# A change to a kernel

A Trainium2 kernel in raw Bass. Each change is traced through the code before it is run; then its result is given, and at the end why.

## The inputs

From the reference program:

~~~python
kernel_name = 'mk_seq_preln_d2_jaxref_r8_7f4aa4'
~~~

The reference program's inputs, by name, type and shape:

~~~text
L0_attn_inputs: float32 [2, 1024, 128]
L0_attn_W_qkv: float32 [128, 4096]
L0_attn_W_out: float32 [2048, 128]
L0_ffn_w_gate: int32 [384, 128]
L0_ffn_w_up: int32 [384, 128]
L0_ffn_w_down: int32 [128, 384]
L1_attn_Wq: float32 [128, 1024]
L1_attn_Wk: float32 [128, 1024]
L1_attn_Wv: float32 [128, 1024]
L1_attn_Wo: float32 [1024, 128]
L1_attn_bo: float32 [128]
L1_ffn_gate_w: float32 [8, 128]
L1_ffn_w1: float32 [8, 128, 128]
L1_ffn_b1: float32 [8, 128]
L1_ffn_w2: float32 [8, 128, 128]
L1_ffn_b2: float32 [8, 128]
~~~

## The kernel

This version passes the check below. Parts that the changes do not touch are left out, as marked.

~~~python
import numpy as np
import concourse.bass as bass
from concourse import mybir
from contextlib import ExitStack
F32 = mybir.dt.float32
F32R = mybir.dt.float32r
I32 = mybir.dt.int32
ALU = mybir.AluOpType
ACT = mybir.ActivationFunctionType
AX = mybir.AxisListType
P = 128
C = 128
BATCH = 2
SEQ = 1024
TOK = BATCH * SEQ
NT = TOK // P
QT = SEQ // P
D = 64
KVH = 16
FH = 384
E = 8
LAG = 3
CAP = int(1.25 * TOK / E)
EPS = 1e-5
MASKED = -1e34
LANES = 4
def alibi_slopes(n):
    base = 2.0 ** (-2.0 ** (-(np.log2(n) - 3)))
    return (base ** np.arange(1, n + 1, dtype=np.float32)).astype(np.float32)
class Core:
    def __init__(self, nc, ctx):
        self.nc = nc
        def sb(name, shape, dt=F32):
            return ctx.enter_context(nc.sbuf_tensor(name, shape, dt))
        def ps(name, cols):
            return ctx.enter_context(nc.psum_tensor(name, [P, cols], F32))
# ... lines 37 to 42 left out
        self.O = ps("O", 512)
        self.PJ = ps("PJ", 512)
def wait_apart(eng, sem, value, passed):
    wait(eng, sem, value)
    if not isinstance(value, int):
        eng.sem_inc(passed, 1)
def wait(eng, sem, value):
    if isinstance(value, int) and value <= 0:
        return
    eng.wait_ge(sem, value)
class Norm:
    def __init__(self, core, ctx, name, exact):
        nc = core.nc
        self.core, self.exact = core, exact
        def sb(n, shape, dt=F32):
            return ctx.enter_context(nc.sbuf_tensor(f"{name}_{n}", shape, dt))
        def sem(n):
            return ctx.enter_context(nc.semaphore(f"{name}_{n}"))
# ... lines 61 to 76 left out
    STEPS = NT // LANES
    def vector(self, dve, hi=None, lo=None):
        nc, x = self.core.nc, self.core.x
        n = [0]
        def then(ins):
            n[0] += 1
            ins.then_inc(self.dve_done, 1)
            dve.wait_ge(self.dve_done, n[0])
        def wide(ap):
            return ap.unsqueeze(2).broadcast_to([P, LANES, C])
        for g in range(self.STEPS):
            s = slice(g * LANES, (g + 1) * LANES)
            then(nc.vector.reduce_sum(self.mean[:, s], x[:, s, :], axis=AX.X))
            then(nc.vector.tensor_scalar(self.mean[:, s], self.mean[:, s], 1.0 / C, None, ALU.mult))
            then(nc.vector.tensor_tensor(self.xn[:, s, :], x[:, s, :], wide(self.mean[:, s]), ALU.subtract))
            then(nc.vector.tensor_tensor(self.sq[:], self.xn[:, s, :], self.xn[:, s, :], ALU.mult))
            then(nc.vector.reduce_sum(self.var[:, s], self.sq[:], axis=AX.X))
            nc.vector.tensor_scalar(self.var[:, s], self.var[:, s], 1.0 / C, EPS, ALU.mult, ALU.add)\
                .then_inc(self.var_ready, 1)
        for g in range(self.STEPS):
            s = slice(g * LANES, (g + 1) * LANES)
            dve.wait_ge(self.std_ready, g + 1)
            then(nc.vector.reciprocal(self.rstd[:, s], self.std[:, s]))
            then(nc.vector.tensor_tensor(self.tmp[:, s], self.rstd[:, s], self.rstd[:, s], ALU.mult))
            then(nc.vector.tensor_tensor(self.tmp[:, s], self.tmp[:, s], self.var[:, s], ALU.mult))
            then(nc.vector.tensor_scalar(self.tmp[:, s], self.tmp[:, s], -0.5, 1.5, ALU.mult, ALU.add))
            then(nc.vector.tensor_tensor(self.rstd[:, s], self.rstd[:, s], self.tmp[:, s], ALU.mult))
            nc.vector.tensor_tensor(self.xn[:, s, :], self.xn[:, s, :], wide(self.rstd[:, s]), ALU.mult)\
                .then_inc(self.xn_ready, 1)
        if not self.exact:
            for g in range(self.STEPS):
                cols = slice(g * 512, (g + 1) * 512)
                dve.wait_ge(self.rounded, g + 1)
                nc.vector.tensor_tensor(lo[:, cols], self.core.TP[g % 2][:], hi[:, cols].bitcast(F32),
                                        ALU.subtract).then_inc(self.split, 1)
    def scalar(self, act, hi=None):
        nc = self.core.nc
        for g in range(self.STEPS):
            s = slice(g * LANES, (g + 1) * LANES)
            act.wait_ge(self.var_ready, g + 1)
            nc.scalar.activation(self.std[:, s], self.var[:, s], ACT.Sqrt).then_inc(self.std_ready, 1)
        for g in range(self.STEPS):
            act.wait_ge(self.turned, g + 1)
            out = self.xT if self.exact else hi
            nc.scalar.activation(out[:, g * 512:(g + 1) * 512], self.core.TP[g % 2][:], ACT.Copy)\
                .then_inc(self.rounded, 1)
    def tensor(self, pe):
        nc = self.core.nc
        for g in range(self.STEPS):
            pe.wait_ge(self.xn_ready, g + 1)
            if g >= 2:
                pe.wait_ge(self.rounded if self.exact else self.split, g - 1)
            for n in range(LANES):
                last = nc.tensor.transpose(self.core.TP[g % 2][:, n * P:(n + 1) * P],
                                           self.xn[:, g * LANES + n, :], self.core.ident[:])
            last.then_inc(self.turned, 1)
class Attention:
    def __init__(self, core, ctx, name, nq, w_q, w_k, w_out, slopes):
        nc = core.nc
        self.core, self.nq, self.name = core, nq, name
        self.w_q, self.w_k, self.w_out = w_q, w_k, w_out
        self.alibi = slopes is not None
        self.n = 2 * nq * QT
        self.groups = self.n // 4
        self.chunks = 12 * self.n // QT
        self.parts = 1 + nq
        self.proj = 2 * self.parts
        self.weights_step = self.n // 2 - 2
        def sb(n, shape, dt=F32):
            return ctx.enter_context(nc.sbuf_tensor(f"{name}_{n}", shape, dt))
        def sem(n):
            return ctx.enter_context(nc.semaphore(f"{name}_{n}"))
        self.xh = sb("xh", [P, TOK], F32R)
        self.xl = sb("xl", [P, TOK], F32R)
        self.V = sb("V", [P, NT, KVH * D])
        if self.alibi:
            self.rel = sb("rel", [P, SEQ])
            self.slopes = sb("slopes", [P, nq * KVH])
            self.slope = sb("slope", [P, nq])
        self.bias = [sb(f"bias{h}", [P, SEQ]) for h in range(nq if self.alibi else 1)]
    def loop_memory(self, ctx):
        nc, name, nq = self.core.nc, self.name, self.nq
        def sb(n, shape, dt=F32):
            return ctx.enter_context(nc.sbuf_tensor(f"{name}_{n}", shape, dt))
        def sem(n):
            return ctx.enter_context(nc.semaphore(f"{name}_{n}"))
        self.raw_qk = sb("raw_qk", [P, self.parts, D])
        self.raw_out = sb("raw_out", [P, nq, C])
        self.w_proj = sb("w_proj", [P, self.parts, 2, 2, D], F32R)
        self.w_o = sb("w_o", [P, nq, C])
        self.KH = [sb(f"KH{b}", [P, SEQ], F32R) for b in range(2)]
        self.KL = [sb(f"KL{b}", [P, SEQ], F32R) for b in range(2)]
        self.Q = [[sb(f"Q{b}{h}", [P, SEQ], F32R) for h in range(nq)] for b in range(2)]
        self.VS = [sb(f"VS{b}", [P, QT, 2, D], F32R) for b in range(2)]
        self.prob = [sb(f"prob{i}", [P, SEQ]) for i in range(4)]
        self.neg_max = sb("neg_max", [P, 4])
        self.row_sum = sb("row_sum", [P, 16])
        self.recip = sb("recip", [P, 16])
        self.PH = [sb(f"PH{g}", [P, 4 * (g + 1), 512], F32R) for g in range(2)]
        self.PL = [sb(f"PL{g}", [P, 4 * (g + 1), 512], F32R) for g in range(2)]
# ... lines 177 to 189 left out
        self.pj_done = sem("pj_done")
        self.pj_hi = sem("pj_hi")
        self.pj_lo = sem("pj_lo")
        self.scored = sem("scored")
# ... lines 194 to 198 left out
        self.valued = sem("valued")
        self.o_copied = sem("o_copied")
        self.out_done = sem("out_done")
        self.recip_done = sem("recip_done")
        self.added = sem("added")
    def place(self, s):
        s %= self.n
        return s // (self.nq * QT), (s // QT) % self.nq, s % QT
    def first_chunk(self, s):
        t = s % QT
        return (s // QT) * 12 + (t if t < 4 else 4 + 2 * (t - 4))
    def score_banks(self, s):
        first = self.first_chunk(s) % 4
        return self.core.scores[:, first * 512:first * 512 + (s % QT + 1) * P]
    def scores_free(self, s):
        users = [k for k in range(s - 4, s)
                 if {c % 4 for c in range(self.first_chunk(k), self.end_chunk(k))}
                 & {c % 4 for c in range(self.first_chunk(s), self.end_chunk(s))}]
        return max(users) + 1
    def end_chunk(self, s):
        return self.first_chunk(s) + (1 if s % QT < 4 else 2)
    def at(self, i, per_turn, count):
        return i * per_turn + count
    def projections(self, s, last):
        half = self.n // 2
        phase, k = s // half, s % half
        if s >= self.n or (phase == 1 and last):
            return None
        at = {2: ([0, 2, 6, 8, 10, 13], [2, 4, 6, 8, 10, 13]), 1: ([0, 2, 3, 5], [1, 2, 4, 6])}[self.nq][phase]
        return (1 - phase, at.index(k)) if k in at else None
    def steps(self, first, last):
        for s in range(self.n + (LAG + 5 if last else 0)):
            def live(k):
                return k < self.n and (k >= 0 or not first)
            yield s, live
    def part_of(self, b, m):
        part, cols = m // 2, slice((m % 2) * 512, (m % 2) * 512 + 512)
        return part, cols
    def sync(self, sp):
        w_q, w_k, w_out, nq = self.w_q, self.w_k, self.w_out, self.nq
        def load(j):
            if not isinstance(j, int) or j > 0:
                sp.wait_ge(self.w_lo, j)
            sp.dma_start(self.raw_qk[:, 0, :], w_k[:, bass.ds(j * D, D)]).then_inc(self.qk_loaded, 16)
            sp.dma_start(self.raw_qk[:, 1:1 + nq, :],
                         w_q[:, bass.ds(j * (nq * D), nq * D)].rearrange("c (h d) -> c h d", d=D))\
                .then_inc(self.qk_loaded, 16)
            if not isinstance(j, int) or j > 0:
                sp.wait_ge(self.w_o_ready, j)
            rows = w_out[bass.ds(j * (nq * D), nq * D), :].rearrange("(h d) c -> d h c", d=D)
            for half in range(2):
                sp.dma_start(self.raw_out[half * D:(half + 1) * D, :, :], rows)\
                    .then_inc(self.out_loaded, 16)
        load(0)
        with sp.Fori(1, KVH) as j:
            load(j)
    def gpsimd(self, pool):
        nc, n, nq = self.core.nc, self.n, self.nq
        PJ = 2 * self.proj
        def w_lo(j, before):
            wait(pool, *before)
            wait(pool, self.w_hi, j + 1)
            wait(pool, self.qk_loaded, (j + 1) * 32)
            for twice in range(2):
                last = nc.gpsimd.tensor_tensor(self.w_proj[:, :, 1, twice, :], self.raw_qk[:],
                                               self.w_proj[:, :, 0, twice, :].bitcast(F32), ALU.subtract)
            last.then_inc(self.w_lo, 1)
            return self.w_lo, j + 1
        def v_lo(j, b, count, before):
            wait(pool, *before)
            wait(pool, self.v_hi, count)
            nc.gpsimd.tensor_tensor(self.VS[b][:, :, 1, :], self.V[:, b * QT:(b + 1) * QT, bass.ds(j * D, D)],
                                    self.VS[b][:, :, 0, :].bitcast(F32), ALU.subtract).then_inc(self.v_lo, 1)
            return self.v_lo, count
        def w_o(j, freed, before):
            wait(pool, *before)
            wait(pool, self.out_loaded, (j + 1) * 32)
            wait_apart(pool, self.out_done, freed, self.pool_passed)
            nc.gpsimd.tensor_copy(self.w_o[:], self.raw_out[:]).then_inc(self.w_o_ready, 1)
            return self.w_o_ready, j + 1
        def bias(j, h, freed, count, before):
            wait(pool, *before)
            wait_apart(pool, self.maxed, freed, self.pool_passed)
            nc.gpsimd.tensor_copy(self.slope[:, h:h + 1], self.slopes[:, bass.ds(j * nq + h, 1)])\
                .then_inc(self.slope_ready, 1)
            wait_apart(pool, self.slope_ready, count, self.pool_passed)
            nc.gpsimd.tensor_scalar(self.bias[h][:], self.rel[:], self.slope[:, h:h + 1], None, ALU.mult)\
                .then_inc(self.bias_ready, 1)
            return self.bias_ready, count
        def project_lo(b, m, event, before):
            part, cols = self.part_of(b, m)
            wait(pool, *before)
            wait(pool, self.pj_hi, event + 1)
            if part == 0:
                hi, lo, rows = self.KH[b][:, cols], self.KL[b][:, cols], slice(0, P)
            else:
                hi = lo = self.Q[b][part - 1][D:P, cols]
                rows = slice(D, P)
            nc.gpsimd.tensor_tensor(lo, self.pj_copy[m % 2][rows, :], hi.bitcast(F32), ALU.subtract)\
                .then_inc(self.pj_lo, 1)
            return self.pj_lo, event + 1
        def turn(i, last, before):
            for s in range(n):
                if pj := self.projections(s, last):
                    phase = s // (n // 2)
                    before = project_lo(*pj, self.at(i, PJ, self.proj * (1 + phase) + pj[1]), before)
                if s == 1 and nq == 2:
                    before = bias(i, 1, self.at(i, n, 0), self.at(i, nq, 2), before)
                if s == 5:
                    before = w_o(i, self.at(i, self.groups, 0), before)
                if s == 6:
                    before = v_lo(i, 1, self.at(i, 2, 2), before)
                if last:
                    continue
                if s == self.weights_step:
                    before = w_lo(i + 1, before)
                if s == n // 2 + 6:
                    before = v_lo(i + 1, 0, self.at(i, 2, 3), before)
                if self.alibi and s == n - (nq - 1) * QT + 2:
                    before = bias(i + 1, 0, self.at(i, n, n - (nq - 1) * QT), self.at(i, nq, nq + 1), before)
        before = w_lo(0, (self.w_lo, 0))
        before = v_lo(0, 0, 1, before)
        if self.alibi:
            before = bias(0, 0, 0, 1, before)
        for m in range(self.proj):
            before = project_lo(0, m, m, before)
        turn(0, False, before)
        def end_of_turn(i):
            return (self.bias_ready, self.at(i, nq, 1)) if self.alibi else (self.v_lo, self.at(i, 2, 1))
        with pool.Fori(1, KVH - 1) as i:
            turn(i, False, end_of_turn(i))
        turn(KVH - 1, True, end_of_turn(KVH - 1))
    def scalar(self, act):
        nc, n, nq = self.core.nc, self.n, self.nq
        G, CH, PJ = self.groups, self.chunks, 2 * self.proj
        def w_hi(j, freed):
            wait(act, self.qk_loaded, (j + 1) * 32)
            wait(act, self.pj_done, freed)
            for twice in range(2):
                last = nc.scalar.activation(self.w_proj[:, :, 0, twice, :], self.raw_qk[:], ACT.Copy)
            last.then_inc(self.w_hi, 1)
        def v_hi(j, b, freed):
            wait(act, self.valued, freed)
            nc.scalar.activation(self.VS[b][:, :, 0, :], self.V[:, b * QT:(b + 1) * QT, bass.ds(j * D, D)],
                                 ACT.Copy).then_inc(self.v_hi, 1)
        def project_hi(b, m, event, freed):
            part, cols = self.part_of(b, m)
            wait(act, self.pj_done, event + 1)
            wait(act, self.scored, freed)
            out = self.KH[b] if part == 0 else self.Q[b][part - 1]
            nc.scalar.activation(out[:, cols], self.core.PJ[:], ACT.Copy)
            wait(act, self.pj_lo, event - 1)
            rows = slice(0, P) if part == 0 else slice(D, P)
            nc.scalar.activation(self.pj_copy[m % 2][rows, :], self.core.PJ[rows, :], ACT.Copy).then_inc(self.pj_hi, 1)
        def round_probs(i, e, c):
            b, h, t = self.place(e)
            g = t // 4
            wait(act, self.turned, self.at(i, CH, c + 1))
            if t % 4 == 0:
                wait(act, self.valued, self.at(i, G, e // 4 - 1))
            k0 = 4 * (c - self.first_chunk(e))
            nk = min(4, t + 1 - k0)
            nc.scalar.activation(self.PH[g][:, k0:k0 + nk, (t % 4) * P:(t % 4 + 1) * P],
                                 self.core.TP[c % 2][:, 0:nk * P].rearrange("p (k q) -> p k q", q=P),
                                 ACT.Copy).then_inc(self.p_hi, 1)
        def turn(i, first, last):
            for s, live in self.steps(first, last):
                if live(s - LAG):
                    round_probs(i, s - LAG, self.first_chunk(s - LAG))
                e = s - LAG - 4
                if e % 4 == 3 and live(e):
                    q = e // 4
                    wait(act, self.valued, self.at(i, G, q + 1))
                    wait(act, self.out_done, self.at(i, G, q - 1))
                    nc.scalar.activation(self.o_sb[q % 2][:], self.core.O[:], ACT.Copy).then_inc(self.o_copied, 1)
                e = s - 1
                if live(e):
                    b, h, t = self.place(e)
                    nk = (t + 1) * P
                    wait(act, self.maxed, self.at(i, n, e + 1))
                    nc.scalar.activation(self.prob[e % 4][:, 0:nk], self.prob[e % 4][:, 0:nk], ACT.Exp,
                                         bias=self.neg_max[:, e % 4:e % 4 + 1], scale=-1.0,
                                         accum_out=self.row_sum[:, e % 16:e % 16 + 1]).then_inc(self.exped, 1)
                if live(s - LAG):
                    for c in range(self.first_chunk(s - LAG) + 1, self.end_chunk(s - LAG)):
                        round_probs(i, s - LAG, c)
                if pj := self.projections(s, last):
                    phase = s // (n // 2)
                    project_hi(*pj, self.at(i, PJ, self.proj * (1 + phase) + pj[1]),
                               self.at(i, n, phase * (n // 2)))
                if s == 6:
                    v_hi(i, 1, self.at(i, G, 0))
                if s == self.weights_step and not last:
                    w_hi(i + 1, self.at(i, PJ, 2 * self.proj))
                if s == n // 2 + 6 and not last:
                    v_hi(i + 1, 0, self.at(i, G, G // 2))
        w_hi(0, 0)
        v_hi(0, 0, 0)
        for m in range(self.proj):
            project_hi(0, m, m, 0)
        turn(0, True, False)
# ... lines 400 to 402 left out
    def vector(self, dve):
        nc, n, nq = self.core.nc, self.n, self.nq
        G, CH, PJ = self.groups, self.chunks, 2 * self.proj
        def rest_of_probs(i, e, c):
            b, h, t = self.place(e)
            g = t // 4
            wait(dve, self.p_hi, self.at(i, CH, c + 1))
            k0 = 4 * (c - self.first_chunk(e))
            nk = min(4, t + 1 - k0)
            cols = slice((t % 4) * P, (t % 4 + 1) * P)
            nc.vector.tensor_tensor(self.PL[g][:, k0:k0 + nk, cols],
                                    self.core.TP[c % 2][:, 0:nk * P].rearrange("p (k q) -> p k q", q=P),
                                    self.PH[g][:, k0:k0 + nk, cols].bitcast(F32), ALU.subtract).then_inc(self.p_lo, 1)
        def turn(i, first, last):
            for s, live in self.steps(first, last):
                if live(s - LAG):
                    rest_of_probs(i, s - LAG, self.first_chunk(s - LAG))
                if s < n:
                    b, h, t = self.place(s)
                    nk = (t + 1) * P
                    if self.alibi and t == 0 and b == 0:
                        wait(dve, self.bias_ready, self.at(i, nq, h + 1))
                    wait(dve, self.turned, self.at(i, CH, self.end_chunk(s - 4)))
                    wait_apart(dve, self.scored, self.at(i, n, s + 1), self.passed)
                    nc.vector.tensor_tensor_reduce(
                        out=self.prob[s % 4][:, 0:nk], in0=self.score_banks(s),
                        in1=self.bias[h if self.alibi else 0][:, SEQ - nk:SEQ], scale=-1.0 / 8, scalar=3e38,
                        op0=ALU.add, op1=ALU.min, accum_out=self.neg_max[:, s % 4:s % 4 + 1]).then_inc(self.maxed, 1)
                if live(s - LAG):
                    for c in range(self.first_chunk(s - LAG) + 1, self.end_chunk(s - LAG)):
                        rest_of_probs(i, s - LAG, c)
                e = s - LAG - 5
                if e % 4 == 3 and live(e):
                    q = e // 4
                    b, h, t = self.place(e)
                    r = 4 * (q % 4)
                    wait(dve, self.exped, self.at(i, n, e + 1))
                    nc.vector.reciprocal(self.recip[:, r:r + 4], self.row_sum[:, r:r + 4]).then_inc(self.recip_done, 1)
                    wait(dve, self.recip_done, self.at(i, G, q + 1))
                    wait(dve, self.out_done, self.at(i, G, q + 1))
                    wait(dve, self.added, self.at(i, G, q))
                    for k in range(4):
                        x = self.core.x[:, b * QT + t - 3 + k, :]
                        last_add = nc.vector.scalar_tensor_tensor(
                            out=x, in0=self.core.O[:, k * C:(k + 1) * C], scalar=self.recip[:, r + k:r + k + 1],
                            in1=x, op0=ALU.mult, op1=ALU.add)
                    last_add.then_inc(self.added, 1)
        turn(0, True, False)
        with dve.Fori(1, KVH - 1) as i:
            turn(i, False, False)
        turn(KVH - 1, False, True)
    def tensor(self, pe):
        nc, n, nq = self.core.nc, self.n, self.nq
        G, CH, PJ = self.groups, self.chunks, 2 * self.proj
        def project(b, m, event, weights):
            part, cols = self.part_of(b, m)
            tok = slice(b * SEQ + cols.start, b * SEQ + cols.stop)
            if m == 0:
                wait(pe, self.w_lo, weights)
            wait(pe, self.pj_hi, event)
            w = [self.w_proj[:, part, k, :, :].rearrange("c a d -> c (a d)") for k in range(2)]
            nc.tensor.matmul(self.core.PJ[:], w[0], self.xh[:, tok], start=True, stop=False)
            nc.tensor.matmul(self.core.PJ[:], w[1], self.xh[:, tok], start=False, stop=False)
            nc.tensor.matmul(self.core.PJ[:], w[0], self.xl[:, tok], start=False, stop=True)\
                .then_inc(self.pj_done, 1)
        def turn_probs(i, e, c):
            b, h, t = self.place(e)
            wait(pe, self.exped, self.at(i, n, e + 1))
            wait(pe, self.p_lo, self.at(i, CH, c - 1))
            k0 = 4 * (c - self.first_chunk(e))
            for k in range(k0, min(k0 + 4, t + 1)):
                mm = nc.tensor.transpose(self.core.TP[c % 2][:, (k - k0) * P:(k - k0 + 1) * P],
                                         self.prob[e % 4][:, k * P:(k + 1) * P], self.core.ident[:])
            mm.then_inc(self.turned, 1)
        def turn(i, first, last):
            for s, live in self.steps(first, last):
                if live(s - LAG):
                    turn_probs(i, s - LAG, self.first_chunk(s - LAG))
                if s < n:
                    b, h, t = self.place(s)
                    if s % (n // 2) == 0:
                        wait(pe, self.pj_lo, self.at(i, PJ, self.proj * (1 + b)))
                    wait(pe, self.maxed, self.at(i, n, self.scores_free(s)))
                    q = self.Q[b][h][:, t * P:(t + 1) * P]
                    for k0 in range(0, (t + 1) * P, 512):
                        k1 = min(k0 + 512, (t + 1) * P)
                        out = self.score_banks(s)[:, k0:k1]
                        nc.tensor.matmul(out, q, self.KH[b][:, k0:k1], start=True, stop=False)
                        mm = nc.tensor.matmul(out, q, self.KL[b][:, k0:k1], start=False, stop=True)
                    mm.then_inc(self.scored, 1)
                for piece in range(2):
                    e = s - LAG - 2 - piece
                    if e % 4 != 3 or not live(e):
                        continue
                    b, h, t = self.place(e)
                    g, q = t // 4, e // 4
                    if piece == 0:
                        wait(pe, self.p_lo, self.at(i, CH, self.end_chunk(e)))
                        wait(pe, self.added, self.at(i, G, q))
                        if e % (n // 2) == 3:
                            wait(pe, self.v_lo, self.at(i, 2, 2 * (e // n) + 1 + b))
                    half = (t + 1) // 2
                    for k in range(piece * half, (piece + 1) * half):
                        lo = max(0, k - 4 * g) * P
                        v = self.VS[b][:, k, :, :].rearrange("k a d -> k (a d)")
                        nc.tensor.matmul(self.core.O[:, lo:512], v, self.PH[g][:, k, lo:512],
                                         start=(k == 0), stop=False)
                        mm = nc.tensor.matmul(self.core.O[:, lo:512], v, self.PL[g][:, k, lo:512],
                                              start=False, stop=(k == t))
                    if piece == 1:
                        mm.then_inc(self.valued, 1)
                if pj := self.projections(s, last):
                    phase = s // (n // 2)
                    project(*pj, self.at(i, PJ, self.proj * (1 + phase) + pj[1]), self.at(i, 1, 1 + phase))
                if live(s - LAG):
                    for c in range(self.first_chunk(s - LAG) + 1, self.end_chunk(s - LAG)):
                        turn_probs(i, s - LAG, c)
                e = s - LAG - 4
                if e % 4 == 3 and live(e):
                    b, h, t = self.place(e)
                    q = e // 4
                    wait(pe, self.o_copied, self.at(i, G, q + 1))
                    if e == 3:
                        wait(pe, self.w_o_ready, self.at(i, 1, 1))
                    for k in range(4):
                        mm = nc.tensor.matmul(self.core.O[:, k * C:(k + 1) * C],
                                              self.o_sb[q % 2][:, k * P:(k + 1) * P], self.w_o[:, h, :],
                                              start=True, stop=True)
                    mm.then_inc(self.out_done, 1)
        for m in range(self.proj):
            project(0, m, m, 1)
        turn(0, True, False)
        with pe.Fori(1, KVH - 1) as i:
            turn(i, False, False)
        turn(KVH - 1, False, True)
def attention_layer(core, name, nq, w_q, w_k, w_v, w_out, slopes, x_in=None, bo=None):
    nc = core.nc
    with ExitStack() as ctx:
        att = Attention(core, ctx, name, nq, w_q, w_k, w_out, slopes)
        with ExitStack() as c1:
            norm = Norm(core, c1, name + "_norm", exact=False)
            wv = c1.enter_context(nc.sbuf_tensor(f"{name}_wv", [P, KVH * D], F32))
            wvh = c1.enter_context(nc.sbuf_tensor(f"{name}_wvh", [P, KVH * D], F32R))
            wvl = c1.enter_context(nc.sbuf_tensor(f"{name}_wvl", [P, KVH * D], F32R))
            bo_row = c1.enter_context(nc.sbuf_tensor(f"{name}_bo", [1, C], F32))
            def sem(n):
                return c1.enter_context(nc.semaphore(f"{name}_{n}"))
            x_loaded, wv_loaded, bo_loaded = sem("x_loaded"), sem("wv_loaded"), sem("bo_loaded")
            wv_hi, wv_lo, const_ready, const_step = sem("wv_hi"), sem("wv_lo"), sem("const_ready"), sem("const_step")
            v_done, v_act, v_dve = sem("v_done"), sem("v_act"), sem("v_dve")
            bo_wide = sem("bo_wide")
            block = c1.enter_context(nc.Block())
            @block.sync
            def _(sp):
                if x_in is not None:
                    for g in range(4):
                        sp.dma_start(core.x[:, 4 * g:4 * g + 4, :],
                                     x_in[4 * g * P:4 * (g + 1) * P, :].rearrange("(n p) c -> p n c", p=P))\
                            .then_inc(x_loaded, 16)
                sp.dma_start(wv[:], w_v).then_inc(wv_loaded, 16)
                if bo is not None:
                    sp.dma_start(bo_row[:], bo.rearrange("(a c) -> a c", a=1)).then_inc(bo_loaded, 16)
            @block.gpsimd
            def _(pool):
                if x_in is not None:
                    nc.gpsimd.memset(core.ident[:], 0.0).then_inc(const_step, 1)
                    nc.gpsimd.memset(core.ones_row[:], 1.0).then_inc(const_step, 1)
                    pool.wait_ge(const_step, 2)
                    nc.gpsimd.affine_select(out=core.ident[:], in_=core.ident[:], compare_op=ALU.not_equal,
                                            fill=1.0, base=0, pattern=[[-1, P]], channel_multiplier=1)\
                        .then_inc(const_ready, 1)
                table = att.rel if att.alibi else att.bias[0]
                if att.alibi:
                    for h in range(att.nq * KVH):
                        nc.gpsimd.memset(att.slopes[:, h:h + 1], float(slopes[h]))
                    nc.gpsimd.iota(table[:], pattern=[[8, SEQ]], base=-8 * (SEQ - P), channel_multiplier=-8,
                                   allow_small_or_imprecise_dtypes=True).then_inc(const_step, 1)
                else:
                    nc.gpsimd.memset(table[:], 0.0).then_inc(const_step, 1)
                pool.wait_ge(const_step, 3 if x_in is not None else 1)
                nc.gpsimd.affine_select(out=table[:], in_=table[:], compare_op=ALU.is_ge, fill=MASKED,
                                        base=SEQ - P, pattern=[[-1, SEQ]], channel_multiplier=1)
            @block.vector
            def _(dve):
                if x_in is not None:
                    dve.wait_ge(x_loaded, 64)
                norm.vector(dve, att.xh, att.xl)
                dve.wait_ge(wv_hi, 1)
                nc.vector.tensor_tensor(wvl[:], wv[:], wvh[:].bitcast(F32), ALU.subtract).then_inc(wv_lo, 1)
                for t in range(NT):
                    dve.wait_ge(v_done, t + 1)
                    nc.vector.tensor_copy(att.V[:, t, 512:1024], core.S[t % 2][:, 512:1024]).then_inc(v_dve, 1)
                if bo is not None:
                    dve.wait_ge(bo_wide, 1)
                    nc.vector.tensor_tensor(core.x[:], core.x[:],
                                            core.PJ[:, 0:C].unsqueeze(1).broadcast_to([P, NT, C]), ALU.add)
            @block.scalar
            def _(act):
                norm.scalar(act, att.xh)
                act.wait_ge(wv_loaded, 16)
                nc.scalar.activation(wvh[:], wv[:], ACT.Copy).then_inc(wv_hi, 1)
                for t in range(NT):
                    act.wait_ge(v_done, t + 1)
                    nc.scalar.activation(att.V[:, t, 0:512], core.S[t % 2][:, 0:512], ACT.Copy).then_inc(v_act, 1)
            @block.tensor
            def _(pe):
# ... lines 609 to 617 left out
                for t in range(NT):
# ... lines 619 to 622 left out
                    for half in range(2):
# ... lines 624 to 627 left out
                        mm = nc.tensor.matmul(out, xl, wvh[:, cols], start=False, stop=True)
                    mm.then_inc(v_done, 1)
        with ExitStack() as c2:
            att.loop_memory(c2)
            block = c2.enter_context(nc.Block())
            @block.sync
            def _(sp):
                att.sync(sp)
            @block.gpsimd
            def _(pool):
                att.gpsimd(pool)
            @block.scalar
            def _(act):
                att.scalar(act)
            @block.vector
            def _(dve):
                att.vector(dve)
            @block.tensor
            def _(pe):
                att.tensor(pe)
def feed_forward(core, w_gate, w_up, w_down):
    nc = core.nc
    NF = FH // P
    SCALE = float(np.float32(1.0 / 127.0))
    with ExitStack() as ctx:
        norm = Norm(core, ctx, "ffn_norm", exact=True)
        def sb(n, shape, dt=F32):
            return ctx.enter_context(nc.sbuf_tensor(f"ffn_{n}", shape, dt))
        def sem(n):
            return ctx.enter_context(nc.semaphore(f"ffn_{n}"))
# ... lines 658 to 664 left out
        downed, added = sem("downed"), sem("added")
        block = ctx.enter_context(nc.Block())
        @block.sync
        def _(sp):
            for k, w in enumerate((w_gate, w_up)):
                sp.dma_start(w_int[k][:], w.rearrange("(n f) c -> f n c", f=P)).then_inc(loaded, 16)
            sp.dma_start(w_int[2][:], w_down.rearrange("c (n f) -> c n f", f=P)).then_inc(loaded, 16)
        @block.gpsimd
        def _(pool):
            pool.wait_ge(loaded, 48)
            for k in range(3):
                nc.gpsimd.tensor_scalar(w_f[k][:], w_int[k][:], SCALE, None, ALU.mult).then_inc(dequant, 1)
        @block.tensor
        def _(pe):
            for k in range(3):
                pe.wait_ge(dequant, k + 1)
                for n in range(NF):
                    mm = nc.tensor.transpose(core.S[k % 2][:, (512 * (k // 2)) + n * P:(512 * (k // 2)) + (n + 1) * P],
                                             w_f[k][:, n, :], core.ident[:])
                mm.then_inc(turned, 1)
            norm.tensor(pe)
            pe.wait_ge(copied, 3)
            def down(c):
                pe.wait_ge(hidden, NF * (c + 1))
                if c >= 1:
                    pe.wait_ge(added, c)
                for k in range(4):
                    for f in range(NF):
                        mm = nc.tensor.matmul(core.O[:, k * C:(k + 1) * C], h[c % 2][:, f, k * P:(k + 1) * P],
                                              w_T[2][:, f, :], start=(f == 0), stop=(f == NF - 1))
                mm.then_inc(downed, 1)
            for c in range(4):
                pe.wait_ge(norm.rounded, c + 1)
# ... lines 698 to 711 left out
        def _(act):
            for k in range(3):
                act.wait_ge(turned, k + 1)
                o = 512 * (k // 2)
                nc.scalar.activation(w_T[k][:], core.S[k % 2][:, o:o + FH].rearrange("p (n c) -> p n c", c=P),
                                     ACT.Copy).then_inc(copied, 1)
            norm.scalar(act)
            for u in range(4 * NF):
                act.wait_ge(gated, u + 1)
                if u >= 2:
                    act.wait_ge(hidden, u - 1)
                nc.scalar.activation(silu[u % 2][:], core.S[u % 2][:, 0:512], ACT.Silu).then_inc(silued, 1)
        @block.vector
        def _(dve):
            norm.vector(dve)
            def add(c):
                dve.wait_ge(downed, c + 1)
                x = core.x[:, 4 * c:4 * c + 4, :]
                nc.vector.tensor_tensor(x, core.O[:].rearrange("p (n c) -> p n c", c=C), x, ALU.add)\
                    .then_inc(added, 1)
            for c in range(4):
                for f in range(NF):
# ... lines 734 to 738 left out
                    nc.vector.tensor_tensor(h[c % 2][:, f, :], core.S[u % 2][:, 512:1024], silu[u % 2][:],
                                            ALU.mult).then_inc(hidden, 1)
                if c >= 1:
                    add(c - 1)
            add(3)
def mixture(core, gate_w, w1, b1, w2, b2):
    nc = core.nc
    with ExitStack() as ctx:
        norm = Norm(core, ctx, "moe_norm", exact=True)
        def sb(n, shape, dt=F32):
            return ctx.enter_context(nc.sbuf_tensor(f"moe_{n}", shape, dt))
        factor = sb("factor", [P, NT, E])
        any_kept = sb("any_kept", [1, 1], I32)
        with ExitStack() as c1:
            def sb1(n, shape, dt=F32):
                return c1.enter_context(nc.sbuf_tensor(f"gate_{n}", shape, dt))
            def sem(n):
                return c1.enter_context(nc.semaphore(f"gate_{n}"))
# ... lines 757 to 768 left out
            def _(sp):
                sp.dma_start(gw[:], gate_w).then_inc(loaded, 16)
            @block.gpsimd
            def _(pool):
                nc.gpsimd.memset(ones[:], 1.0).then_inc(consts, 1)
                nc.gpsimd.iota(order[:], pattern=[[-1, E]], base=E, channel_multiplier=0,
                               allow_small_or_imprecise_dtypes=True).then_inc(consts, 1)
            @block.tensor
            def _(pe):
                pe.wait_ge(loaded, 16)
                nc.tensor.transpose(core.PJ[:, 0:E], gw[:], core.ident[0:E, 0:E]).then_inc(gw_turned, 1)
                norm.tensor(pe)
                pe.wait_ge(gw_copied, 1)
                pe.wait_ge(norm.rounded, norm.STEPS)
                for t in range(NT):
                    mm = nc.tensor.matmul(core.PJ[:, t * E:(t + 1) * E], norm.xT[:, t * P:(t + 1) * P], gwT[:],
                                          start=True, stop=True)
                mm.then_inc(logits_done, 1)
                pe.wait_ge(consts, 2)
                pe.wait_ge(counted, 1)
                nc.tensor.matmul(core.O[:, 0:E], ones[:], count[:], start=True, stop=True).then_inc(summed, 1)
            @block.scalar
            def _(act):
                act.wait_ge(gw_turned, 1)
                nc.scalar.activation(gwT[:], core.PJ[:, 0:E], ACT.Copy).then_inc(gw_copied, 1)
                norm.scalar(act)
                act.wait_ge(shifted, 1)
                nc.scalar.activation(probs[:], left[:], ACT.Exp).then_inc(exped, 1)
# ... lines 797 to 800 left out
                def then(ins):
                    n[0] += 1
                    ins.then_inc(dve_done, 1)
                    dve.wait_ge(dve_done, n[0])
                def by_row(ap):
                    return ap.unsqueeze(2).broadcast_to([P, NT, E])
                def by_expert(ap):
                    return ap.unsqueeze(1).broadcast_to([P, NT, E])
# ... lines 809 to 817 left out
                def top(p, out):
                    then(nc.vector.reduce_max(most[:], p[:], AX.X))
                    then(nc.vector.tensor_tensor(score[:], p[:], by_row(most[:]), ALU.is_equal))
                    then(nc.vector.tensor_tensor(score[:], score[:], by_expert(order[:]), ALU.mult))
                    then(nc.vector.reduce_max(most[:], score[:], AX.X))
                    then(nc.vector.tensor_tensor(out[:], score[:], by_row(most[:]), ALU.is_equal))
# ... lines 824 to 835 left out
def experts(core, xT, factor, any_kept, w1, b1, w2, b2):
    nc = core.nc
    CH = 4
    with ExitStack() as ctx:
        def sb(n, shape, dt=F32):
            return ctx.enter_context(nc.sbuf_tensor(f"exp_{n}", shape, dt))
        def sem(n):
            return ctx.enter_context(nc.semaphore(f"exp_{n}"))
# ... lines 844 to 848 left out
        upped, silued, downed, added = sem("upped"), sem("silued"), sem("downed"), sem("added")
# ... lines 850 to 855 left out
                def load(e):
                    wait(sp, downed, e * CH)
                    one = bass.ds(e, 1)
                    sp.dma_start(w[0][:], w1[one, :, :].rearrange("e f c -> (e f) c")).then_inc(loaded, 16)
                    sp.dma_start(w[1][:], w2[one, :, :].rearrange("e g f -> (e g) f")).then_inc(loaded, 16)
                    sp.dma_start(b1_col[:], b1[one, :].rearrange("e f -> f e")).then_inc(loaded, 16)
                    sp.dma_start(b2_row[:], b2[one, :]).then_inc(loaded, 16)
# ... lines 863 to 866 left out
        def _(pe):
            kept = pe.value_load(any_kept[0:1, 0:1], min_val=0, max_val=1)
            with pe.If(kept > 0):
                def expert(e):
                    wait(pe, loaded, (e + 1) * 64)
                    for k in range(2):
                        mm = nc.tensor.transpose(core.TP[k][:, 0:P], w[k][:], core.ident[:])
                    mm.then_inc(turned, 1)
                    wait(pe, copied, e + 1)
                    def down(c):
                        wait(pe, silued, e * CH + (c + 1))
                        wait(pe, added, e * CH + (c - 1))
                        for k in range(4):
                            out = out_bank[c % 2][:, k * P:(k + 1) * P]
                            nc.tensor.matmul(out, h[c % 2][:, k * P:(k + 1) * P], wT[1][:], start=True, stop=False)
                            mm = nc.tensor.matmul(out, core.ones_row[:], b2_row[:], start=False, stop=True)
                        mm.then_inc(downed, 1)
                    for c in range(CH):
                        wait(pe, silued, e * CH + (c - 1))
# ... lines 886 to 894 left out
        def _(act):
            kept = act.value_load(any_kept[0:1, 0:1], min_val=0, max_val=1)
            with act.If(kept > 0):
                def expert(e):
                    wait(act, turned, e + 1)
                    wait(act, downed, e * CH)
                    for k in range(2):
                        last = nc.scalar.activation(wT[k][:], core.TP[k][:, 0:P], ACT.Copy)
                    last.then_inc(copied, 1)
                    for c in range(CH):
                        wait(act, upped, e * CH + (c + 1))
                        wait(act, downed, e * CH + (c - 1))
                        nc.scalar.activation(h[c % 2][:], core.S[c % 2][:, 0:512], ACT.Silu, bias=b1_col[:, 0:1])\
                            .then_inc(silued, 1)
# ... lines 909 to 912 left out
        def _(dve):
            kept = dve.value_load(any_kept[0:1, 0:1], min_val=0, max_val=1)
            with dve.If(kept > 0):
                def expert(e):
                    for c in range(CH):
                        wait(dve, downed, e * CH + (c + 1))
                        wait(dve, added, e * CH + c)
                        for k in range(4):
                            t = 4 * c + k
                            last = nc.vector.scalar_tensor_tensor(
                                out=core.x[:, t, :], in0=out_bank[c % 2][:, k * P:(k + 1) * P],
                                scalar=factor[:, t, bass.ds(e, 1)], in1=core.x[:, t, :], op0=ALU.mult, op1=ALU.add)
                        last.then_inc(added, 1)
                expert(0)
                with dve.Fori(1, E) as e:
                    expert(e)
def store(core, out):
    nc = core.nc
    with nc.semaphore("stored") as stored, nc.Block() as block:
        @block.sync
        def _(sp):
            sp.dma_start(out.rearrange("(n p) c -> p n c", p=P), core.x[:]).then_inc(stored, 16)
            sp.wait_ge(stored, 16)
def program(nc, inputs, out):
    with ExitStack() as ctx:
        core = Core(nc, ctx)
# ... lines 939 to 949 left out
_INS = ['L0_attn_inputs', 'L0_attn_W_qkv', 'L0_attn_W_out', 'L0_ffn_w_gate', 'L0_ffn_w_up', 'L0_ffn_w_down',
        'L1_attn_Wq', 'L1_attn_Wk', 'L1_attn_Wv', 'L1_attn_Wo', 'L1_attn_bo',
        'L1_ffn_gate_w', 'L1_ffn_w1', 'L1_ffn_b1', 'L1_ffn_w2', 'L1_ffn_b2']
def kernel(**inputs):
# ... lines 954 to 958 left out
    for name in _INS:
        a = np.ascontiguousarray(inputs[name])
        arrays[name] = a
        aps[name] = nc.dram_tensor(name, a.shape, mybir.dt.from_np(a.dtype), kind="ExternalInput").ap()
    out = nc.dram_tensor("out", (BATCH, SEQ, C), F32, kind="ExternalOutput").ap()
# ... lines 964 to 967 left out
~~~

## The check

Each version is built for the chip and then run in the instruction-level simulator with its race detector on. The run must end, and the outputs must be finite and agree with the reference within bounds. A version can fail by a data race, a semaphore race, a deadlock, NaN or inf, wrong values, a read of memory that it has not written, or a refusal by the build. The simulator fills memory that was never written with NaN and refuses most reads of bytes that still belong to an earlier tile.

## Change 1, to the kernel above

~~~diff
--- before.py
+++ after.py
@@ -141,6 +141,8 @@
         self.chunks = 12 * self.n // QT
         self.parts = 1 + nq
         self.proj = 2 * self.parts
+        self.when = {2: ([0, 3, 5, 8, 11, 13], [3, 4, 7, 9, 11, 13]),
+                     1: ([0, 1, 3, 5], [1, 3, 4, 5])}[nq]
         self.weights_step = self.n // 2 - 2
         def sb(n, shape, dt=F32):
             return ctx.enter_context(nc.sbuf_tensor(f"{name}_{n}", shape, dt))
@@ -224,8 +226,14 @@
         phase, k = s // half, s % half
         if s >= self.n or (phase == 1 and last):
             return None
-        at = {2: ([0, 2, 6, 8, 10, 13], [2, 4, 6, 8, 10, 13]), 1: ([0, 2, 3, 5], [1, 2, 4, 6])}[self.nq][phase]
+        at = self.when[phase]
         return (1 - phase, at.index(k)) if k in at else None
+    def projected(self, s, last):
+        half = self.n // 2
+        steps = list(self.when[0]) + ([] if last else [half + k for k in self.when[1]])
+        return self.proj + sum(k <= s for k in steps)
+    def outputs(self, s):
+        return (s - LAG - 4) // 4
     def steps(self, first, last):
         for s in range(self.n + (LAG + 5 if last else 0)):
             def live(k):
@@ -282,7 +290,8 @@
             nc.gpsimd.tensor_copy(self.slope[:, h:h + 1], self.slopes[:, bass.ds(j * nq + h, 1)])\
                 .then_inc(self.slope_ready, 1)
             wait_apart(pool, self.slope_ready, count, self.pool_passed)
-            nc.gpsimd.tensor_scalar(self.bias[h][:], self.rel[:], self.slope[:, h:h + 1], None, ALU.mult)\
+            nc.gpsimd.tensor_tensor(self.bias[h][:], self.rel[:],
+                                    self.slope[:, h:h + 1].broadcast_to([P, SEQ]), ALU.mult)\
                 .then_inc(self.bias_ready, 1)
             return self.bias_ready, count
         def project_lo(b, m, event, before):
@@ -444,7 +453,7 @@
                     for k in range(4):
                         x = self.core.x[:, b * QT + t - 3 + k, :]
                         last_add = nc.vector.scalar_tensor_tensor(
-                            out=x, in0=self.core.O[:, k * C:(k + 1) * C], scalar=self.recip[:, r + k:r + k + 1],
+                            out=x, in0=self.core.PJ[:, k * C:(k + 1) * C], scalar=self.recip[:, r + k:r + k + 1],
                             in1=x, op0=ALU.mult, op1=ALU.add)
                     last_add.then_inc(self.added, 1)
         turn(0, True, False)
@@ -454,12 +463,13 @@
     def tensor(self, pe):
         nc, n, nq = self.core.nc, self.n, self.nq
         G, CH, PJ = self.groups, self.chunks, 2 * self.proj
-        def project(b, m, event, weights):
+        def project(b, m, event, weights, outputs):
             part, cols = self.part_of(b, m)
             tok = slice(b * SEQ + cols.start, b * SEQ + cols.stop)
             if m == 0:
                 wait(pe, self.w_lo, weights)
             wait(pe, self.pj_hi, event)
+            wait(pe, self.added, outputs)
             w = [self.w_proj[:, part, k, :, :].rearrange("c a d -> c (a d)") for k in range(2)]
             nc.tensor.matmul(self.core.PJ[:], w[0], self.xh[:, tok], start=True, stop=False)
             nc.tensor.matmul(self.core.PJ[:], w[1], self.xh[:, tok], start=False, stop=False)
@@ -498,7 +508,7 @@
                     g, q = t // 4, e // 4
                     if piece == 0:
                         wait(pe, self.p_lo, self.at(i, CH, self.end_chunk(e)))
-                        wait(pe, self.added, self.at(i, G, q))
+                        wait(pe, self.o_copied, self.at(i, G, q))
                         if e % (n // 2) == 3:
                             wait(pe, self.v_lo, self.at(i, 2, 2 * (e // n) + 1 + b))
                     half = (t + 1) // 2
@@ -513,7 +523,8 @@
                         mm.then_inc(self.valued, 1)
                 if pj := self.projections(s, last):
                     phase = s // (n // 2)
-                    project(*pj, self.at(i, PJ, self.proj * (1 + phase) + pj[1]), self.at(i, 1, 1 + phase))
+                    project(*pj, self.at(i, PJ, self.proj * (1 + phase) + pj[1]), self.at(i, 1, 1 + phase),
+                            self.at(i, G, self.outputs(s)))
                 if live(s - LAG):
                     for c in range(self.first_chunk(s - LAG) + 1, self.end_chunk(s - LAG)):
                         turn_probs(i, s - LAG, c)
@@ -522,15 +533,17 @@
                     b, h, t = self.place(e)
                     q = e // 4
                     wait(pe, self.o_copied, self.at(i, G, q + 1))
+                    wait(pe, self.added, self.at(i, G, q))
+                    wait(pe, self.pj_hi, self.at(i, PJ, self.projected(s, last)))
                     if e == 3:
                         wait(pe, self.w_o_ready, self.at(i, 1, 1))
                     for k in range(4):
-                        mm = nc.tensor.matmul(self.core.O[:, k * C:(k + 1) * C],
+                        mm = nc.tensor.matmul(self.core.PJ[:, k * C:(k + 1) * C],
                                               self.o_sb[q % 2][:, k * P:(k + 1) * P], self.w_o[:, h, :],
                                               start=True, stop=True)
                     mm.then_inc(self.out_done, 1)
         for m in range(self.proj):
-            project(0, m, m, 1)
+            project(0, m, m, 1, 0)
         turn(0, True, False)
         with pe.Fori(1, KVH - 1) as i:
             turn(i, False, False)
~~~

### Trace

1. The hunks in order.
- `__init__`: new `self.when`, two step lists per `nq`.
- `projections` reads `self.when`. New `projected(s, last)` counts projections issued through step s. New `outputs(s)` = `(s - 7) // 4`.
- Pool `bias`: `tensor_scalar` becomes `tensor_tensor` with `slope` broadcast to [P, SEQ].
- Vector add: `in0` moves from bank `O` to bank `PJ`.
- `project`: new argument and `wait(pe, self.added, outputs)`.
- P·V start: the wait on `added` ≥ q becomes `o_copied` ≥ q.
- The call of `project` in `turn` passes `at(i, G, outputs(s))`.
- Output matmuls: destination `PJ`, with new waits on `added` ≥ q and `pj_hi` ≥ `projected(s, last)`. The prologue calls pass 0.

2. Sizes. For `nq` = 2: n = 32, G = 8, CH = 48, proj = 6, PJ = 12, half = 16. Projections fall at s = 0, 3, 5, 8, 11, 13 and 19, 20, 23, 25, 27, 29. For `nq` = 1: n = 16, G = 4, proj = 4; steps 0, 1, 3, 5 and 9, 11, 12, 13. Each list has `proj` entries, so all m values are produced. The instantiation lies in `program`, which is left out; the branch `if s == 1 and nq == 2`, which prepares an alibi bias, together with the `nq` = 2 list, shows that case is meant for one layer.

3. Pool operand. `slope` is [P, 1] in SBUF, written by the `tensor_copy` that increments `slope_ready`, and the wait on `slope_ready` stands between. Both inputs and the output are SBUF, so GPSIMD's ban on PSUM is not touched. The product is the same. Closed.

4. Is bank `O` safe with the shorter wait? Group q of P·V starts with `start=(k == 0)` after `o_copied` ≥ q, so the copy of group q-1 out of `O` has ended. Nothing else in the loop now writes or reads `O`. `o_sb[q % 2]` is refilled only after `out_done` ≥ q-1. Closed.

5. Is `PJ` safe from a projection overwriting an output that the vector engine still needs? Output q is issued at `e = s - 7 = 4q + 3`, s = 4q + 10, after the projection of the same step. Outputs before the projection of step s number floor((s-7)/4), exactly `outputs(s)`. At s = 0 of a middle turn this is 8i - 2, and outputs -2 and -1 come at s = 2 and 6. In turn 0 negative values skip the wait. The count is exact.

6. The other direction: output q over an unread projection. `projected(10, False)` is 6 + 4 = 10 in turn 0 for `nq` = 2 (steps 0, 3, 5, 8), and `pj_hi` rises on the second ACT read of `PJ`, the first being ahead of it on ACT's FIFO. In the last turn the phase 1 list is dropped, as `projections` drops it. `added` ≥ q covers the preceding output. Closed for data.

7. The new wait in `project` makes PE depend on the vector engine within a step, so progress is the next question. The add of group q comes on the vector engine at `e = s - 8 = 4q + 3`, s = 4q + 11. The projection of step s needs q up to `outputs(s) - 1`. When s ≡ 3 mod 4, the needed add is in the vector engine's own step s, at its end.
The vector order in a step is: first chunk of `rest_of_probs`, score reduce, remaining chunks of `rest_of_probs`, then the add.
The PE order is: first chunk of `turn_probs`, scores, P·V, `project`, then remaining chunks of `turn_probs`.
So does a remaining chunk exist at such a step? It does when (s-3) % 8 ≥ 4.

8. The projection steps with s ≡ 3 mod 4 for `nq` = 2:
- s = 3: s-3 = 0, t = 0, one chunk, clear; the added count is 8i - 1, whose last add is at step 3.
- s = 11: s-3 = 8, t = 0, clear.
- s = 19: s-3 = 16, t = 0, clear.
- s = 27: s-3 = 24, t = 0, clear.
- s = 23: s-3 = 20, t = 4, two chunks.

For `nq` = 1, s = 3 and 11 both give t = 0; no projection step there is 7 mod 8.

9. Step 23 of turn 0, with values. `projections(23, False)`: phase 1, k = 7, index 2 in `[3, 4, 7, 9, 11, 13]`, so `project(0, 2, ...)` runs. Its wait is `added` ≥ `outputs(23)` = 16 // 4 = 4. The adds so far are q = 0, 1, 2 at vector steps 11, 15, 19: `added` = 3. The fourth is at vector step 23 (e = 15).
`first_chunk(20)` = 2·12 + 4 = 28 and `end_chunk(20)` = 30. Before that add the vector engine runs `rest_of_probs(0, 20, 29)`, which waits for `p_hi` ≥ 30.
ACT gives the thirtieth `p_hi` in `round_probs(0, 20, 29)`, which waits for `turned` ≥ 30.
PE gives the thirtieth `turned` in `turn_probs(0, 20, 29)`, which its program places after `project` of step 23.
PE waits for vector, vector for ACT, ACT for PE. No other instruction increments `added`, `p_hi` or `turned` in this block.

10. Could an engine run past the wait? The semaphore waits are in each engine's own stream, and PE's reorder window, as the Trainium skill's TensorE page has it, only pulls weight loads ahead; matmuls keep program order. The transposes behind the wait cannot start. The old schedule had 6 and 8 in its phase 1 list too, but its `project` did not wait for `added`, so no such cycle arose.

11. Remaining places. The output at s = 4q + 10 waits for `added` ≥ q, from vector step 4q + 7, and its `pj_hi` needs an earlier ACT step, whose remaining chunk, if any, PE has already turned. Pool's `w_o` at s = 5 waits for outputs PE issues at s = 6, before the next projection at 8. These do not cycle.

12. The layer with `nq` = 2 is expected to stop at step 23 of its first turn, on every schedule. No race or wrong value was found ahead of it. The forecast is a deadlock among PE, vector and ACT.

Verdict before the run: it deadlocks (chance of passing: 4 in 100).

### Result

The version deadlocked.

~~~text
DeadlockException: Deadlock detected!
simulate(): machine quiescent with 14 timeline(s) still parked — deadlock:
  Core 0: ACT waits for PE, PE waits for DVE, DVE waits for ACT.
  The program has branches, so an instruction said to be still to come may never run.
  Core 0: ACT is stuck at I-946 (EventSemaphore, just before kernel.py:370): a0_turned (Sem135) is 29 and must be >= 30. PE I-3181 (Matmult, kernel.py:484) would add 1, but comes 4 instructions after I-3176, where PE is stuck; 114 more instructions would add to it.
  Core 0: PE is stuck at I-3176 (Matmult, kernel.py:474): a0_added (Sem142) is 3 and must be >= 4. DVE I-1932 (TensorScalarPtr, kernel.py:455) would add 1, but comes 6 instructions after I-1923, where DVE is stuck; 20 more instructions would add to it.
  Core 0: DVE is stuck at I-1923 (TensorTensor, kernel.py:422): a0_p_hi (Sem136) is 
~~~

## Trying a fix

Step 9 found this cycle: `a0_added` 3 against 4 is PE's `project` wait at step 23, and `a0_turned` 29 against 30 is chunk 29. DVE's `a0_p_hi` line is cut. Issuing the remaining `turn_probs` before `project` mends every two-chunk step and keeps the new schedule.

~~~diff
--- before.py
+++ after.py
@@ -522,11 +522,11 @@
                     if piece == 1:
                         mm.then_inc(self.valued, 1)
+                if live(s - LAG):
+                    for c in range(self.first_chunk(s - LAG) + 1, self.end_chunk(s - LAG)):
+                        turn_probs(i, s - LAG, c)
                 if pj := self.projections(s, last):
                     phase = s // (n // 2)
                     project(*pj, self.at(i, PJ, self.proj * (1 + phase) + pj[1]), self.at(i, 1, 1 + phase),
                             self.at(i, G, self.outputs(s)))
-                if live(s - LAG):
-                    for c in range(self.first_chunk(s - LAG) + 1, self.end_chunk(s - LAG)):
-                        turn_probs(i, s - LAG, c)
                 e = s - LAG - 4
                 if e % 4 == 3 and live(e):
~~~

At step 23 PE now issues the thirtieth `turned` first, ACT raises `p_hi`, and the vector engine reaches its fourth `added`. The moved transposes need only `exped` and `p_lo` counts from earlier work. ACT already rounds these chunks before `project_hi`, so the orders agree. `project` still precedes the output matmuls, which keeps the counts for `PJ`. A later fault in the middle turns or the second layer, hidden by this early stop, is the remaining risk. Chance of passing: 88 in 100.

The patched version passed the check.

The pass confirms that the step 23 cycle was the fault, and no second fault appeared; the patched version was not run on a chip. The patch cures it: every wait stays and the orders agree. It changes only PE's order: `project` now comes after the remaining transposes wherever a step has both. The vector engine's add placed before its remaining `rest_of_probs` would also open the cycle by the code.

## Why change 1 failed

The rule comes from the code's orders and the message: no engine passes its own wait, so a new wait must not stand ahead of work on which its own increment depends. In the first kernel `project` did not wait for `added`, because outputs went to `O`. A chip would hang too: the Trainium skill keeps matmuls in program order, ACT and DVE in FIFO order, and names unsatisfiable waits as a cause of hangs.

The trace in hindsight. Step 9 decided it, and the message bears out its counts. Steps 7 and 8 singled out step 23 as the only projection step with s ≡ 3 mod 4 and a second chunk; a recount of both lists agrees. Step 10 likens the old list's 6 and 8 to this case, but they do not match it: they are steps 22 and 24, and neither is 3 mod 4. No old projection step is both 3 mod 4 and a two-chunk step, so the new wait closes this cycle only together with the move to step 23.

Step 2 inferred the `nq` = 2 layer from printed branches, with `program` left out. The result supports it, since the two counts awaited fit a projection step of that schedule and none of the `nq` = 1 schedule. The failing run did not reach what steps 3 to 6 and 11 closed beyond step 23. The patched version keeps those lines, and it passed.

To carry over. When an engine gets a new wait, or a wait moves to another step, list for every step what each engine places before and after that wait and its increment, and follow the chain through every engine between them; include the steps where optional work, such as a second chunk, coincides with the wait.
